# A change to a kernel

A Trainium2 kernel in raw Bass. Each change is traced through the code before it is run; then its result is given, and at the end why.

## The inputs

From the reference program:

~~~python
kernel_name = 'mk_metaformer_d2_conv_nchw512_r4_e0ccdc'
~~~

The reference program's inputs, by name, type and shape:

~~~text
x: float32 [16, 128, 24, 24]
L0_conv_codebook: float32 [1024]
L0_conv_bias: float32 [128]
L0_ffn_Wg: float32 [128, 8]
L0_ffn_W1: float32 [8, 128, 512]
L0_ffn_W2: float32 [8, 512, 128]
L1_conv_bias: float32 [128]
L1_conv_up_filter: float32 [12]
L1_conv_down_filter: float32 [12]
L1_ffn_router_w: float32 [128, 8]
L1_ffn_w1: float32 [8, 128, 256]
L1_ffn_w2: float32 [8, 256, 128]
L1_ffn_w3: float32 [8, 128, 256]
~~~

## The kernel

This version passes the check below. Parts that the changes do not touch are left out, as marked.

~~~python
from contextlib import ExitStack, contextmanager
import numpy as np
import concourse.bass as bass
from concourse import mybir
F32 = mybir.dt.float32
F32R = mybir.dt.float32r
BF16 = mybir.dt.bfloat16
I32 = mybir.dt.int32
U32 = mybir.dt.uint32
ALU = mybir.AluOpType
ACT = mybir.ActivationFunctionType
AX = mybir.AxisListType
P = 128
IMAGES, SIDE = 16, 24
PIXELS = SIDE * SIDE
TOKENS = IMAGES * PIXELS
TILES = TOKENS // P
EXPERTS = 8
FF = 512
BLOCKS = 2 * TILES + EXPERTS
TABLE = BLOCKS + 8
REGION = TOKENS + P
# ... lines 23 to 29 stand in the diff
LAST_P = (CGS - 1) * SIDE
TAPS, HALO = 7, 3
WPAD = SIDE + 2 * HALO
NW = SIDE * IMAGES
KLEN = TAPS * CP
WRING, NRING = 4, 3
ROWS = 5
TPX = ROWS * SIDE
QT = 5
IG = 4
IMAGE_GROUPS = IMAGES // IG
GROUPS = IMAGE_GROUPS * QT
NC = IG * P
CHOICES = 2 * IG
ANSWERS = GROUPS * TPX * CHOICES
# ... lines 45 to 47 left out
PPX = 2 * UP
N_UP = 2 * ROWS + 4
N_DOWN = 2 * ROWS
# ... lines 51 to 60 left out
def pixels(q):
    return (ROWS if q < QT - 1 else SIDE - ROWS * (QT - 1)) * SIDE
# ... lines 63 to 65 left out
def need(eng, sem, value, beat=None):
    if isinstance(value, int) and value <= 0:
        return
    eng.wait_ge(sem, value)
    if beat is not None:
        eng.sem_inc(beat, 1)
def last_user(n, ring, turn):
    return n - ring if n >= ring else max(m for m in range(turn) if m % ring == n) - turn
def groups(eng, step, between=None):
    for q in range(QT):
        step(0, q)
    if between is not None:
        between()
    with eng.Fori(1, IMAGE_GROUPS) as ig:
        for q in range(QT):
            step(ig, q)
def before(ig, q):
    if q:
        return ig, q - 1
    return None if isinstance(ig, int) and ig == 0 else (ig - 1, QT - 1)
class Chain:
    def __init__(self, eng, sem, base=0):
        self.eng, self.sem, self.base, self.n = eng, sem, base, 0
    def after(self, ins, beat=None):
        ins.then_inc(self.sem, 1)
        self.n += 1
        need(self.eng, self.sem, self.base + self.n, beat)
def conv0_phase(nc, io, r, xs, x):
    with ExitStack() as ctx:
        sb = lambda n, s, d=F32: ctx.enter_context(nc.sbuf_tensor(n, s, d))
        sem = ctx.enter_context(stage_semaphores(nc, ""))
        cen = sb("c0_cen", [P, NW, CIN])
        part, rstd = sb("c0_part", [P, NW]), sb("c0_rstd", [P, NW])
# ... lines 99 to 106 left out
        ps = [ctx.enter_context(nc.psum_tensor(f"c0_acc{i}", [P, 512], F32)) for i in range(4)]
        mean_w_in, consts_in, route_consts, blank_in = sem("c0_mean_w_in"), sem("c0_consts_in"), sem("c0_route_consts"), sem("c0_blank_in")
        x_in = [sem(f"c0_x_in{i}") for i in range(4)]
        w_in = [sem(f"c0_w_in{i}") for i in range(WRING)]
        (cleared, ones_set, summed, mean_ready, centred, squared, var_summed, var_ready, var_eps, std_ready, inverted, rstd_ready,
         before_ready) = (sem("c0_" + n) for n in ("cleared", "ones", "summed", "mean", "centred", "squared", "var_summed", "var",
                                                   "var_eps", "std", "inverted", "rstd", "before"))
        wh_ready, w_free, normed, ph_ready, split_ready, acc_ready, scaled, acc_free = (
            sem("c0_" + n) for n in ("wh", "w_free", "normed", "ph", "split", "acc", "scaled", "acc_free"))
# ... lines 116 to 119 left out
        def _(sp):
            for q in range(4):
                sp.dma_start(x[0:CP, quarter(q), :], io["xh"][:, quarter(q), :]).then_inc(x_in[q], 16)
            for i in range(CIN):
                if i >= WRING:
                    sp.wait_ge(w_free, i - WRING + 1)
                sp.dma_start(wring[0:CP, i % WRING, :], io["w0"][i]).then_inc(w_in[i % WRING], 16)
# ... lines 127 to 129 left out
        def _(pool):
# ... lines 131 to 133 left out
            nc.gpsimd.memset(nrm[:, :, :, HALO + SIDE:, :].rearrange("p s g w t -> p (s g) w t"), 0.0).then_inc(cleared, 1)
# ... lines 135 to 138 left out
            for i in range(CIN):
                if i >= NRING:
                    pool.wait_ge(split_ready, i - NRING + 1)
                nc.gpsimd.tensor_tensor(nrm[0:CP, i % NRING, :, HALO:HALO + SIDE, :].rearrange("p g w t -> p g (w t)"),
                                        cen[0:CP, :, i].rearrange("p (g n) -> p g n", g=IMAGE_GROUPS),
                                        rstd[0:CP, :].rearrange("p (g n) -> p g n", g=IMAGE_GROUPS), ALU.mult).then_inc(normed, 1)
        @block.scalar
        def _(act):
# ... lines 147 to 152 left out
            act.dma_start(r.iota8[:].rearrange("p a e -> p (a e)"), io["iota8"]).then_inc(route_consts, 16)
            act.dma_start(r.blank[:].rearrange("p e c -> p (e c)"), io["blank"]).then_inc(route_consts, 16)
            act.dma_start(xs[EXPERTS * REGION:, :], io["blank_rows"]).then_inc(blank_in, 16)
# ... lines 156 to 160 left out
            def high_w(i):
                act.wait_ge(w_in[i % WRING], 16 * (i // WRING + 1))
                if i >= 2:
                    act.wait_ge(acc_ready, i - 1)
                nc.scalar.activation(wh[0:CP, i % 2], wring[0:CP, i % WRING], ACT.Copy).then_inc(wh_ready, 1)
            def high_x(i):
                act.wait_ge(normed, i + 1)
                nc.scalar.activation(ph[0:CP, i % 2], nrm[0:CP, i % NRING], ACT.Copy).then_inc(ph_ready, 1)
            def scale_out(i):
                act.wait_ge(acc_ready, i + 1)
                acc = ps[i % 4][0:CP, 0:NW].rearrange("p (a b t) -> p a b t", b=2, t=IG)
                for odd in range(2):
                    ins = nc.scalar.activation(acc[:, :, odd, :], acc[:, :, odd, :], ACT.Identity, bias=bias[0:CP, i:i + 1],
                                               scale=osign[0:CP, (i + odd) % 2:(i + odd) % 2 + 1])
                ins.then_inc(scaled, 1)
# ... lines 176 to 178 left out
            nc.scalar.activation(rstd[0:CP], rstd[0:CP], ACT.Sqrt).then_inc(std_ready, 1)
# ... lines 180 to 193 left out
        def _(pe):
# ... lines 195 to 199 left out
            def variance(q):
                pe.wait_ge(var_summed, q + 1)
                nc.tensor.matmul(ps_stat[q][0:CP, Q:2 * Q], mean_w[0:CP], part[0:CP, quarter(q)], start=True, stop=True
                                 ).then_inc(var_ready, 1)
# ... lines 204 to 209 left out
            for i in range(CIN):
# ... lines 211 to 215 left out
                for n in range(3 * TAPS):
                    kw, (w, v) = n // 3, parts[n % 3]
                    ins = nc.tensor.matmul(ps[i % 4][0:CP, 0:NW], w[0:CP, h, kw * CP:(kw + 1) * CP], v[0:CP, h, :, kw:kw + SIDE, :].rearrange("p g w t -> p g (w t)"),
                                           start=n == 0, stop=n == 3 * TAPS - 1)
                ins.then_inc(acc_ready, 1)
        @block.vector
        def _(dve):
            def add_up(q):
                dve.wait_ge(x_in[q], 16)
                nc.vector.tensor_reduce(part[0:CP, quarter(q)], x[0:CP, quarter(q), :], AX.X, ALU.add).then_inc(summed, 1)
# ... lines 226 to 230 left out
            def sum_squares(q):
# ... lines 232 to 234 left out
                nc.vector.tensor_reduce(part[0:CP, quarter(q)], sq[0:CP, quarter(q), :], AX.X, ALU.add).then_inc(var_summed, 1)
            def add_eps(q):
                dve.wait_ge(var_ready, q + 1)
# ... lines 238 to 246 left out
            def add_out(i):
                dve.wait_ge(scaled, i + 1)
                nc.vector.tensor_tensor(x[0:CP, :, i], ps[i % 4][0:CP, 0:NW], x[0:CP, :, i], ALU.add).then_inc(acc_free, 1)
# ... lines 250 to 266 left out
            nc.vector.tensor_copy(r.before[:], before_f[:]).then_inc(before_ready, 1)
            dve.wait_ge(consts_in, 48)
            dve.wait_ge(std_ready, 1)
            nc.vector.reciprocal(rstd[0:CP], rstd[0:CP]).then_inc(inverted, 1)
            dve.wait_ge(inverted, 1)
            nc.vector.tensor_tensor(rstd[0:CP], rstd[0:CP], check[0:CP], ALU.mult).then_inc(rstd_ready, 1)
# ... lines 273 to 285 left out
class Routing:
    def __init__(self, nc, ctx):
        sb = lambda n, s, d=F32: ctx.enter_context(nc.sbuf_tensor(n, s, d))
        self.x = sb("x", [P, GROUPS, IG, P])
        self.ident = sb("ident", [P, P])
        self.before = sb("before", [P, P], BF16)
        self.ones = sb("ones", [P, P], BF16)
        self.blank = sb("blank", [P, EXPERTS, PAY])
        self.iota8 = sb("iota8", [P, CHOICES, EXPERTS])
        self.region = sb("region", [P, IG * EXPERTS])
        self.block_no = sb("block_no", [1, TABLE])
        self.dest = sb("dest", [P, GROUPS, CHOICES], I32)
        self.wg = sb("wg", [P, 2, EXPERTS])
        self.table = sb("table", [1, 2, TABLE], I32)
        self.gh = sb("gh", [P, N_UP * PPX], F32R)
        self.gl = sb("gl", [P, N_UP * PPX], F32R)
        self.down = sb("down", [P, N_DOWN * TPX])
class ExpertWeights:
    def __init__(self, nc, ctx, layer):
        sb = lambda n, d=F32: ctx.enter_context(nc.sbuf_tensor(f"{n}_{layer}", [P, EXPERTS * FF], d))
        self.w1h, self.w1l, self.w2 = sb("w1h", F32R), sb("w1l", F32R), sb("w2")
        self.w1f = self.w1l[:].bitcast(F32)
def weights_load(wt, eng, io, layer, w_in):
    k2 = FF // P if layer == 0 else FF // P // 2
    eng.dma_start(wt.w1f, io[f"w1_{layer}"].rearrange("p e f -> p (e f)")).then_inc(w_in, 16)
# ... lines 311 to 358 stand in the diff
        self.rank, self.prod = sb("rank", [P, IG * EXPERTS]), sb("prod", [P, IG, 2, EXPERTS])
        self.slot_f, self.slot = sb("slot_f", [P, CHOICES]), sb("slot", [P, QT, CHOICES], I32)
        self.count, self.tail_i = sb("count", [P, EXPERTS]), sb("tail_i", [1, EXPERTS], I32)
        self.nblk_i, self.nblk, self.upto = sb("nblk_i", [P, EXPERTS], I32), sb("nblk", [P, EXPERTS]), sb("upto", [P, EXPERTS])
        self.passed = sb("passed", [1, TABLE, EXPERTS])
        self.t_e, self.t_prev, self.t_j, self.t_f = (sb(f"tab{i}", [1, TABLE]) for i in range(4))
        self.ps_t, self.ps_l, self.ps_rank = ps("t"), ps("l"), ps("rank")
        self.scattered = [sem(f"scattered{q}") for q in range(QT)]
        (self.chain, self.pool_beat, self.xn_ready, self.turned, self.xnt_ready, self.logits_ready,
         self.picked_ready, self.gap_ready, self.exp_ready, self.rank_ready, self.slot_ready, self.counted,
         self.tail_ready, self.tails, self.cleared, self.dve_beat) = (
            sem(f"route_{n}") for n in ("chain", "pool_beat", "xn", "turned", "xnt", "logits", "picked", "gap", "exp",
                             "rank", "slot", "counted", "tail", "tails", "cleared", "dve_beat"))
def route_clear(ro, pool):
    ro.nc.gpsimd.memset(ro.xn[:], 0.0).then_inc(ro.cleared, 1)
    ro.nc.gpsimd.memset(ro.earlier[:], 0.0).then_inc(ro.cleared, 1)
def route_normalise(ro, dve, ig, q):
    px = pixels(q)
    if isinstance(ig, int) and ig == 0 and q == 0:
        dve.wait_ge(ro.cleared, 2)
    need(dve, ro.scattered[q], 16 * CHOICES * ig)
    ro.nc.vector.tensor_copy(
        ro.xn[0:px, q, :, :, DEST].bitcast(I32),
        ro.r.dest[0:px, bass.ds(QT * ig + q, 1), :].rearrange("p a (t k) -> p k (a t)", k=2))
    norm_apply(ro.norm, dve, ig, q, ro.xn[0:px, q, 0, :, 0:P],
                    ro.r.x[0:px, bass.ds(QT * ig + q, 1)].rearrange("p a t c -> p (a t) c"))
def route_copy_rows(ro, act, ig, q):
    px = pixels(q)
    need(act, ro.norm.applied, QT * ig + q + 1)
    ro.nc.scalar.activation(ro.xn[0:px, q, 1, :, 0:P], ro.xn[0:px, q, 0, :, 0:P], ACT.Copy).then_inc(ro.xn_ready, 1)
def route_turn(ro, pe, ig, q):
    px, g = pixels(q), QT * ig + q
    need(pe, ro.norm.applied, g + 1)
    need(pe, ro.xnt_ready, g)
    for t in range(IG):
        ins = ro.nc.tensor.transpose(ro.ps_t[:, t * P:t * P + px], ro.xn[0:px, q, 0, t, 0:P], ro.r.ident[0:px, 0:px])
    ins.then_inc(ro.turned, 1)
def route_copy_turned(ro, act, ig, q):
    px, g = pixels(q), QT * ig + q
    need(act, ro.turned, g + 1)
    need(act, ro.logits_ready, g)
    ro.nc.scalar.activation(ro.xnt[:, :, 0:px], ro.ps_t[:].rearrange("p (t x) -> p t x", x=P)[:, :, 0:px], ACT.Copy
                              ).then_inc(ro.xnt_ready, 1)
def route_logits(ro, pe, ig, q):
    px, g = pixels(q), QT * ig + q
    need(pe, ro.xnt_ready, g + 1)
    need(pe, ro.picked_ready, g)
    for t in range(IG):
        ins = ro.nc.tensor.matmul(ro.ps_l[0:px, t * EXPERTS:(t + 1) * EXPERTS], ro.xnt[:, t, 0:px],
                                    ro.r.wg[:, ro.layer, :], start=True, stop=True)
    ins.then_inc(ro.logits_ready, 1)
def route_pick(ro, dve, ig, q):
    nc, px, g = ro.nc, pixels(q), QT * ig + q
    ch = Chain(dve, ro.chain, (PICK_STEPS + PLACE_STEPS) * g)
    need(dve, ro.logits_ready, g + 1, ro.dve_beat)
    cols = lambda t: ro.ps_l[0:px, t * EXPERTS:(t + 1) * EXPERTS]
    for t in range(IG):
        ins = nc.vector.max(ro.top[0:px, t, :], cols(t))
    ch.after(ins, ro.dve_beat)
    for t in range(IG):
# ... lines 419 to 427 stand in the diff
                            ).then_inc(ro.chain, 1)
def route_exponent(ro, act, ig, q):
    px, g = pixels(q), QT * ig + q
    need(act, ro.gap_ready, g + 1)
    ro.nc.scalar.activation(ro.ex[0:px], ro.gap[0:px], ACT.Exp).then_inc(ro.exp_ready, 1)
def route_ranks(ro, pe, ig, q):
    nc, px, g = ro.nc, pixels(q), QT * ig + q
    need(pe, ro.picked_ready, g + 1)
    out = lambda t: ro.ps_rank[0:px, t * EXPERTS:IG * EXPERTS]
    nc.tensor.matmul(out(0), ro.r.before[0:px, 0:px], ro.picked[0:px].rearrange("p t e -> p (t e)"), start=True, stop=False)
    for t in range(IG - 1):
        nc.tensor.matmul(out(t + 1), ro.r.ones[0:px, 0:px],
                         ro.picked[0:px, t, :].unsqueeze(1).to_broadcast([px, IG - 1 - t, EXPERTS]), start=False, stop=False)
    nc.tensor.matmul(out(0), ro.r.ones[:, 0:px], ro.earlier[:].unsqueeze(1).to_broadcast([P, IG, EXPERTS]),
                     start=False, stop=True).then_inc(ro.rank_ready, 1)
def route_place(ro, dve, ig, q):
    nc, px, g = ro.nc, pixels(q), QT * ig + q
    ch = Chain(dve, ro.chain, (PICK_STEPS + PLACE_STEPS) * g + PICK_STEPS)
    need(dve, ro.exp_ready, g + 1)
    nc.vector.tensor_scalar(ro.den[0:px], ro.ex[0:px], 1.0, None, ALU.add)
    need(dve, ro.rank_ready, g + 1)
    need(dve, ro.chain, ch.base)
    nc.vector.tensor_tensor(ro.earlier[0:px], ro.earlier[0:px], ro.group_sum[0:px], ALU.add)
    ch.after(nc.vector.tensor_tensor(ro.rank[0:px], ro.ps_rank[0:px, 0:IG * EXPERTS], ro.r.region[0:px], ALU.add))
    nc.vector.reciprocal(ro.xn[0:px, q, 0, :, WEIGHT], ro.den[0:px])
    rank = ro.rank[0:px].rearrange("p (t e) -> p t e", e=EXPERTS).unsqueeze(2).to_broadcast([px, IG, 2, EXPERTS])
    ch.after(nc.vector.tensor_tensor(ro.prod[0:px], ro.onehot[0:px], rank, ALU.mult))
    nc.vector.tensor_tensor(ro.xn[0:px, q, 1, :, WEIGHT], ro.ex[0:px], ro.xn[0:px, q, 0, :, WEIGHT], ALU.mult)
    ch.after(nc.vector.tensor_reduce(ro.slot_f[0:px], ro.prod[0:px].rearrange("p t k e -> p (t k) e"), AX.X, ALU.add))
    need(dve, ro.scattered[q], 16 * CHOICES * ig)
    ch.after(nc.vector.tensor_copy(ro.slot[0:px, q], ro.slot_f[0:px]))
    dve.sem_inc(ro.slot_ready, 1)
def route_scatter(ro, pool, ig, q):
    px, g = pixels(q), QT * ig + q
    need(pool, ro.xn_ready, g + 1, ro.pool_beat)
    need(pool, ro.slot_ready, g + 1, ro.pool_beat)
    for t in range(IG):
        for k in range(2):
            c = 2 * t + k
            ro.nc.gpsimd.indirect_dma_start(ro.xs, bass.IndirectOffsetOnAxis(ap=ro.slot[0:px, q, c:c + 1], axis=0),
                                              ro.xn[0:px, q, k, t, :], None).then_inc(ro.scattered[q], 16)
def route_count_all(ro, pe):
    pe.wait_ge(ro.chain, (PICK_STEPS + PLACE_STEPS) * GROUPS)
    ro.nc.tensor.matmul(ro.ps_rank[:, 0:EXPERTS], ro.r.ones[:], ro.earlier[:], start=True, stop=True
                          ).then_inc(ro.counted, 1)
def route_make_table(ro, dve):
    nc, r = ro.nc, ro.r
    ch = Chain(dve, ro.chain, (PICK_STEPS + PLACE_STEPS) * GROUPS)
    dve.wait_ge(ro.counted, 1)
    ch.after(nc.vector.tensor_copy(ro.count[:], ro.ps_rank[:, 0:EXPERTS]))
    nc.vector.tensor_tensor(ro.tail_i[:], ro.count[0:1], r.region[0:1, 0:EXPERTS], ALU.add).then_inc(ro.tail_ready, 1)
# ... lines 479 to 489 left out
    ch.after(nc.vector.tensor_tensor(ro.passed[:], ro.passed[:], wide(ro.nblk), ALU.mult))
    ch.after(nc.vector.tensor_reduce(t_prev[:], ro.passed[:], AX.X, ALU.add))
    ch.after(nc.vector.tensor_tensor(t_j[:], r.block_no[:], t_prev[:], ALU.subtract))
    ch.after(nc.vector.tensor_scalar(t_j[:], t_j[:], float(P), None, ALU.mult))
    ch.after(nc.vector.scalar_tensor_tensor(t_f[:], t_e[:], float(REGION), t_j[:], ALU.mult, ALU.add))
    nc.vector.tensor_copy(r.table[:, 0, :], t_f[:])
    ch.after(nc.vector.tensor_scalar(t_e[:], t_e[:], float(EXPERTS - 1), None, ALU.min))
    n, shift = TABLE, 1
    while shift < 8:
        n -= shift
        ch.after(nc.vector.scalar_tensor_tensor(t_e[:, 0:n], t_e[:, shift:shift + n], float(EXPERTS ** shift), t_e[:, 0:n],
                                                ALU.mult, ALU.add))
        shift *= 2
    nc.vector.tensor_copy(r.table[:, 1, 0:n], t_e[:, 0:n])
def route_store_tails(ro, sp):
    sp.wait_ge(ro.tail_ready, 1)
    for e in range(EXPERTS):
        end = sp.value_load(ro.tail_i[0:1, e:e + 1], min_val=0, max_val=EXPERTS * REGION - P)
        sp.dma_start(ro.xs[bass.ds(end, P), :], ro.r.blank[:, e, :]).then_inc(ro.tails, 16)
    sp.wait_ge(ro.tails, 16 * EXPERTS)
def route_finish(ro, pool):
    for q in range(QT):
        pool.wait_ge(ro.scattered[q], 16 * CHOICES * IMAGE_GROUPS)
# ... lines 513 to 526 stand in the diff
                sp.dma_start(x1d[ig].rearrange("p w t c -> p (w t) c"), c0_x[0:CP, ig * SIDE * IG:(ig + 1) * SIDE * IG, :]
                             ).then_inc(x_out[ig], 16)
            def load(ig, q):
                if q == 0:
                    sp.wait_ge(x_out[ig], 16)
                if ig:
                    sp.wait_ge(ro.norm.applied, QT * (ig - 1) + q + 1)
                for row in range(pixels(q) // SIDE):
                    for cg in range(CGS):
                        cw = CIN if cg < CGS - 1 else LAST_CIN
                        sp.dma_start(r.x[row * SIDE:(row + 1) * SIDE, QT * ig + q, :, cg * CIN:cg * CIN + cw],
                                     x1d[ig, cg * SIDE + ROWS * q + row, :, :, 0:cw]).then_inc(x_in[q], 16)
            def load_weights():
                for dst, name in ((fa, "up_a"), (fb, "up_b"), (r.down, "down_a"), (down_b, "down_b")):
                    sp.dma_start(dst[:], io[name].rearrange("p m k -> p (m k)")).then_inc(factors_in, 16)
                weights_load(wt, sp, io, 0, w_in)
            for q in range(QT):
                load(0, q)
            load_weights()
            for ig in range(1, IMAGE_GROUPS):
                for q in range(QT):
                    load(ig, q)
# ... lines 549 to 606 stand in the diff
    with ExitStack() as ctx:
        sb = lambda n, s, d=F32: ctx.enter_context(nc.sbuf_tensor(f"e{layer}_{n}", s, d))
        sem = ctx.enter_context(stage_semaphores(nc, f"e{layer}_"))
        ps = lambda n: [ctx.enter_context(nc.psum_tensor(f"e{layer}_ps_{n}{i}", [P, 512], F32)) for i in range(2)]
        U, AHEAD = 8, 7
        xg = sb("xg", [P, U, PAY])
        dest, weight = sb("dest", [P, U], I32), sb("weight", [P, U])
        xh, xl = sb("xh", [P, 2, P], F32R), sb("xl", [P, 2, P], F32R)
        gate = sb("gate", [P, 2, FF // 2]) if layer else None
        h, ht, y = sb("h", [P, 2, HID]), sb("ht", [P, 2, HID]), sb("y", [P, U, P])
        ps_x, ps_h, ps_ht, ps_y = ps("x"), ps("h"), ps("ht"), ps("y")
        x_in = [sem(f"x_in{s}") for s in range(U)]
        stored = [sem(f"stored{s}") for s in range(U)]
        x_turned, x_split, h_ready, gated, hid_ready, h_turned, ht_ready, y_done, y_ready, hi_done, pool_beat = (
            sem(n) for n in ("x_turned", "x_split", "h_ready", "gated", "hid_ready", "h_turned", "ht_ready", "y_done",
# ... lines 622 to 624 left out
        def steps(eng, step):
            for s in range(U):
                step(0, s, True)
# ... lines 628 to 631 left out
        def _(sp):
            row = lambda b: sp.value_load(r.table[0:1, 0, bass.ds(b, 1)], min_val=0, max_val=EXPERTS * REGION + (SPARE - 1) * P)
            def load(b, slot, again):
# ... lines 635 to 637 left out
                sp.dma_start(xg[:, slot, :], xs[bass.ds(start, P), :]).then_inc(x_in[slot], 16)
            for s in range(AHEAD):
                load(s, s, False)
            def step(it, s, first):
                b = U * it + s
                load(b + AHEAD, (s + AHEAD) % U, not first or s + AHEAD >= U)
            steps(sp, step)
            for s in range(U):
                sp.wait_ge(x_in[s], 16 * (STEPS + (1 if s < AHEAD else 0)))
        @block.gpsimd
        def _(pool):
            def step(it, s, first):
                pool.wait_ge(y_ready, U * it + s + 1)
                pool.sem_inc(pool_beat, 1)
                nc.gpsimd.indirect_dma_start(ys, bass.IndirectOffsetOnAxis(ap=dest[:, s:s + 1], axis=0),
                                             y[:, s, :], None).then_inc(stored[s], 16)
# ... lines 654 to 657 left out
        def _(pe):
# ... lines 659 to 662 left out
            def turn_x(b, s, turn_no, early):
                pe.wait_ge(x_in[s % U], 16 * (turn_no + 1))
# ... lines 665 to 676 left out
            def turn_h(b, s, early):
# ... lines 678 to 680 left out
                for c in range(chunks):
                    ins = nc.tensor.transpose(ps_ht[s % 2][:, c * P:(c + 1) * P], h[:, s % 2, c * P:(c + 1) * P], r.ident[:])
                ins.then_inc(h_turned, 1)
            def second_product(b, s, w, early):
# ... lines 685 to 687 left out
                for c in range(chunks):
                    ins = nc.tensor.matmul(ps_y[s % 2][:, 0:P], ht[:, s % 2, c * P:(c + 1) * P],
                                           wt.w2[:, bass.ds(w + c * P, P)], start=c == 0, stop=c == chunks - 1)
                ins.then_inc(y_done, 1)
# ... lines 692 to 700 left out
            def step(it, s, first):
                b = U * it + s
                turn_h(b, s, first and s < 2)
                turn_x(b + 3, s + 3, it + (1 if s + 3 >= U else 0), False)
                if s == 0:
                    begin = 1 if first else 0
                    experts = experts_from(0 if first else b - 1)
                    for n in range(8):
                        w[begin + n] = weights_of(experts, n)
                if not (first and s == 0):
                    second_product(b - 1, s - 1, w[s], first and s < 3)
                first_product(b + 2, s + 2, w[s + 3], False)
                if s == 3:
                    begin = 9 if first else 8
                    experts = experts_from(8 if first else b + 4)
                    for n in range(begin, U + 3):
                        w[n] = weights_of(experts, n - begin)
# ... lines 718 to 720 left out
        def _(act):
# ... lines 722 to 738 left out
            def step(it, s, first):
                b = U * it + s
                if not (first and s == 0):
                    answer(b - 1, s - 1)
                activate(b + 2, s + 2, False)
# ... lines 744 to 746 left out
        def _(dve):
# ... lines 748 to 772 left out
            def step(it, s, first):
                b = U * it + s
                dve.wait_ge(h_turned, b + 1)
                if not (first and s < 2):
                    dve.wait_ge(y_done, b - 1)
                nc.vector.tensor_copy(ht[:, s % 2, :], ps_ht[s % 2][:, 0:HID]).then_inc(ht_ready, 1)
                if layer:
                    gate_product(b + 1, s + 1, first and s == 0)
                split(b + 3, s + 3, it + (s + 3) // U, False)
# ... lines 782 to 784 left out
class Answers:
    def __init__(self, nc, ctx, sem, r, ys, ring):
        self.nc, self.r, self.ring = nc, r, ring
        self.places = ys[0:ANSWERS].rearrange("(g p n) c -> p g (n c)", p=TPX, n=CHOICES)
        self.y = ctx.enter_context(nc.sbuf_tensor(f"answers_{ring}", [P, ring, IG, 2, P], F32))
        self.y_in = [sem(f"y_in{i}") for i in range(ring)]
        self.half, self.added, self.beat = sem("half"), sem("added"), sem("add_beat")
def answers_load(an, sp, ig, q):
    px, s = pixels(q), q % an.ring
    need(sp, an.added, QT * ig + last_user(q, an.ring, QT) + 1)
    sp.dma_start(an.y[0:px, s].rearrange("p t k c -> p (t k c)"),
                 an.places[0:px, bass.ds(QT * ig + q, 1), :].rearrange("p a n -> p (a n)")).then_inc(an.y_in[s], 16)
def answers_add(an, eng, vector, ig, q):
    px, s, g = pixels(q), q % an.ring, QT * ig + q
# ... lines 799 to 801 left out
    vector.tensor_tensor(x, x, an.y[0:px, s, :, 0, :], ALU.add).then_inc(an.half, 1)
    need(eng, an.half, g + 1, an.beat)
    vector.tensor_tensor(x, x, an.y[0:px, s, :, 1, :], ALU.add).then_inc(an.added, 1)
def conv1_phase(nc, io, r, wt, xs, ys):
    with ExitStack() as ctx:
        sb = lambda n, s, d=F32: ctx.enter_context(nc.sbuf_tensor(f"c1_{n}", s, d))
        sem = ctx.enter_context(stage_semaphores(nc, "c1_"))
        ro = Router(nc, ctx, sem, r, 1, xs)
        an = Answers(nc, ctx, sem, r, ys, 2)
        lnc = Norm(nc, ctx, sem, "lnc", 1e-6)
        R = 10
# ... lines 813 to 815 left out
        ps_y = [ctx.enter_context(nc.psum_tensor(f"c1_py{i}", [P, 512], F32)) for i in range(2)]
        ps_z = [ctx.enter_context(nc.psum_tensor(f"c1_pz{i}", [P, 512], F32)) for i in range(3)]
        (xf_clear, bias_in, bias_high, bias_split, xh_ready, xl_ready, y_raw, y_copied, y_leaky, y_clip, down_done,
         z_added, w_in, w_split) = (
            sem(n) for n in ("xf_clear", "bias_in", "bias_high", "bias_split", "xh", "xl", "y_raw", "y_copied", "y_leaky", "y_clip",
# ... lines 821 to 826 left out
        DOWN = [last_pair(q) + LAG for q in range(QT)]
        after = lambda n: [s + n for s in DOWN]
# ... lines 829 to 860 left out
        def _(pool):
            nc.gpsimd.memset(xf[:], 0.0).then_inc(xf_clear, 1)
            def add(ig, q):
# ... lines 864 to 879 left out
        def _(pe):
            def three(out, wcols, k, mv_h, mv_l, start, stop):
                for n, (w, v) in enumerate(((r.gl, mv_h), (r.gh, mv_l), (r.gh, mv_h))):
                    ins = nc.tensor.matmul(out, w[0:k, wcols], v, start=start and n == 0, stop=stop and n == 2)
                return ins
            def up(ig, p):
# ... lines 886 to 894 left out
                for j, (m, k, q) in enumerate(parts):
                    ins = three(ps_y[p % 2][0:PPX, :], up_w(m), k, xh[0:k, q, :], xl[0:k, q, :], j == 0, j == len(parts) - 1)
                ins.then_inc(y_raw, 1)
            def down(ig, p):
                need(pe, y_clip, PAIRS * ig + p + 1)
                t, rho = divmod(p, ROWS)
                for q, m in ((t - 1, ROWS + rho), (t, rho)):
# ... lines 902 to 906 left out
                    ins = nc.tensor.matmul(ps_z[q % 3][0:rows, :], r.down[0:PPX, m * TPX:m * TPX + rows], c[0:PPX, p % R, :],
                                           start=p == ROWS * q, stop=p == last_pair(q))
                ins.then_inc(down_done, 1)
            def step(it, n):
                for ig, p in pair(it, n):
                    up(ig, p)
                for ig, q in due(it, n, after(7)):
                    route_logits(ro, pe, ig, q)
                for ig, q in due(it, n, after(9)):
                    route_ranks(ro, pe, ig, q)
                for ig, p in pair(it, n - LAG):
                    down(ig, p)
                for ig, q in due(it, n, after(4)):
                    route_turn(ro, pe, ig, q)
# ... lines 921 to 924 left out
        def _(act):
            act.wait_ge(bias_in, 32)
            for q in range(QT):
                ins = nc.scalar.activation(xh[:, q], xf[:, 0], ACT.Copy)
            ins.then_inc(bias_high, 1)
            def high_x(ig, q):
# ... lines 931 to 933 left out
                nc.scalar.activation(xh[0:px, q], xf[0:px, q % 2], ACT.Copy).then_inc(xh_ready, 1)
            def copy_y(ig, p):
                need(act, y_raw, PAIRS * ig + p + 1)
                need(act, y_leaky, PAIRS * ig + last_user(p, 2, PAIRS) + 1)
                nc.scalar.activation(a[0:PPX, p % 2, :], ps_y[p % 2][0:PPX, :], ACT.Copy).then_inc(y_copied, 1)
            def step(it, n):
                for ig, p in pair(it, n):
                    copy_y(ig, p)
                for ig, q in due(it, n, HIGH):
                    high_x(ig, q)
                for ig, q in due(it, n, ROOT):
                    norm_root(lnc, act, ig, q)
                for ig, q in due(it, n, after(2)):
                    norm_root(ro.norm, act, ig, q)
                for ig, q in due(it, n, after(4)):
                    route_copy_rows(ro, act, ig, q)
                for ig, q in due(it, n, after(5)):
                    route_copy_turned(ro, act, ig, q)
                for ig, q in due(it, n, after(8)):
                    route_exponent(ro, act, ig, q)
            turns(act, step)
            act.wait_ge(w_in, 32)
            nc.scalar.activation(wt.w1h[:], wt.w1f, ACT.Copy).then_inc(w_split, 1)
        @block.vector
        def _(dve):
            dve.wait_ge(bias_high, 1)
            for q in range(QT):
                ins = nc.vector.tensor_tensor(xl[:, q], xf[:, 0], xh[:, q].bitcast(F32), ALU.subtract)
# ... lines 962 to 994 left out
            def step(it, n):
                for ig, p in pair(it, n):
                    leaky(ig, p)
                for ig, q in due(it, n, SCALE):
                    norm_scale(lnc, dve, ig, q)
                    normalise(ig, q)
                for ig, q in due(it, n, after(3)):
                    norm_scale(ro.norm, dve, ig, q)
                    route_normalise(ro, dve, ig, q)
                for ig, q in due(it, n, SPLIT):
                    low_x(ig, q)
                for ig, q in due(it, n, MEASURE):
                    measure(ig, q)
                for ig, q in due(it, n, after(1)):
                    sum_z(ig, q)
                for ig, q in due(it, n, after(7)):
                    route_pick(ro, dve, ig, q)
                for ig, q in due(it, n, after(9)):
                    route_place(ro, dve, ig, q)
# ... lines 1014 to 1017 left out
def combine_phase(nc, r, ys, out):
    with ExitStack() as ctx:
        sem = ctx.enter_context(stage_semaphores(nc, "m_"))
# ... lines 1021 to 1037 left out
def host_layouts(a):
# ... lines 1039 to 1086 left out
    fa, fb = np.zeros((P, N_UP, PPX), f32), np.zeros((P, N_UP, PPX), f32)
# ... lines 1088 to 1099 left out
    fa, fb = np.zeros((P, N_DOWN, TPX), f32), np.zeros((P, N_DOWN, TPX), f32)
# ... lines 1101 to 1107 left out
def metaformer(nc, io, out):
    dram = lambda n, rows, cols: nc.dram_tensor(n, (rows, cols), F32).ap()
    x1 = nc.dram_tensor("x1", (IMAGE_GROUPS, CP, SIDE, IG, CIN), F32).ap()
    xs, ys = dram("routed", EXPERTS * REGION + SPARE * P, PAY), dram("answers", ANSWERS + (EXPERTS + SPARE) * P, P)
    with ExitStack() as ctx:
        r = Routing(nc, ctx)
        with ExitStack() as inner:
            x = inner.enter_context(nc.sbuf_tensor("c0_x", [P, NW, CIN], F32))
            conv0_phase(nc, io, r, xs, x)
            wt = ExpertWeights(nc, inner, 0)
            route0_phase(nc, io, r, wt, xs, x, x1)
            expert_phase(nc, r, wt, 0, xs, ys)
        with ExitStack() as inner:
            wt = ExpertWeights(nc, inner, 1)
# ... lines 1122 to 1134 left out
~~~

## The check

Each version is built for the chip and then run in the instruction-level simulator with its race detector on. The run must end, and the outputs must be finite and agree with the reference within bounds. A version can fail by a data race, a semaphore race, a deadlock, NaN or inf, wrong values, a read of memory that it has not written, or a refusal by the build. The simulator fills memory that was never written with NaN and refuses most reads of bytes that still belong to an earlier tile. The race detector takes semaphore waits and drains, with what follows from them, as order. Queue order serves between TensorE's matmuls and transposes, except in the row-tile case below; on another engine it does not order a compute instruction's write after an earlier compute instruction's read, whatever the distance. It also counts as data races, when nothing orders them, two engines on one PSUM bank and 32-partition quadrant, reads included; two matmuls from different row tiles of one tiling mode into one bank and quadrant; and two Pool instructions in which different Q7 cores both read or both write the same 16 partitions, the cores being counted from each operand's start partition. A wait on an engine's compute instruction covers its earlier compute instructions. Most reads of SBUF or PSUM bytes last written under another tensor's name are refused, padding included.

## Change 1, to the kernel above

~~~diff
--- before.py
+++ after.py
@@ -23,7 +23,7 @@
 SPARE = TABLE - 2 * TILES
 PAY = 132
 DEST, WEIGHT = P, P + 1
-NORM_STEPS, PICK_STEPS, PLACE_STEPS = 3, 6, 4
+NORM_STEPS, PICK_STEPS, PLACE_STEPS = 2, 5, 4
 CGS, CIN = 5, 26
 CP = CGS * SIDE
 LAST_CIN = P - CIN * (CGS - 1)
@@ -311,48 +311,52 @@
     eng.dma_start(wt.w2[:].rearrange("p (e k) -> p e k", e=EXPERTS)[:, :, 0:k2 * P],
                   io[f"w2_{layer}"].rearrange("p e c d -> p e (c d)")).then_inc(w_in, 16)
 class Norm:
-    def __init__(self, nc, ctx, sem, name, eps):
+    def __init__(self, nc, ctx, sem, name, eps, ring=1):
         sb = lambda n, s: ctx.enter_context(nc.sbuf_tensor(f"{name}_{n}", s, F32))
-        self.nc, self.eps = nc, eps
-        self.stats, self.mv = sb("stats", [P, IG, 6]), sb("mv", [P, IG, 2])
-        self.rstd = sb("rstd", [P, IG])
-        self.chain, self.beat = sem(f"{name}_chain"), sem(f"{name}_beat")
+        self.nc, self.eps, self.ring = nc, eps, ring
+        self.stats, self.mv = sb("stats", [P, IG, 6]), sb("mv", [P, ring, IG, 2])
+        self.rstd = sb("rstd", [P, ring, IG])
+        self.chain, self.beat, self.inverted = sem(f"{name}_chain"), sem(f"{name}_beat"), sem(f"{name}_inverted")
         self.var_ready, self.std_ready, self.applied = (sem(f"{name}_{n}") for n in ("var", "std", "applied"))
+def norm_slot(m, g):
+    return g % m.ring if m.ring > 1 else 0
 def norm_measure(m, dve, ig, q, x):
     nc, px, g = m.nc, pixels(q), QT * ig + q
+    i = norm_slot(m, g)
     ch = Chain(dve, m.chain, NORM_STEPS * g)
     for t in range(IG):
         ins = nc.vector.bn_stats(m.stats[0:px, t, :], x[:, t, :])
     ch.after(ins, m.beat)
     for t in range(IG):
-        ins = nc.vector.bn_aggr(m.mv[0:px, t, :], m.stats[0:px, t, :])
+        ins = nc.vector.bn_aggr(m.mv[0:px, i, t, :], m.stats[0:px, t, :])
     ch.after(ins)
-    nc.vector.tensor_scalar(m.rstd[0:px], m.mv[0:px, :, 1], m.eps, None, ALU.add).then_inc(m.var_ready, 1)
+    nc.vector.tensor_scalar(m.rstd[0:px, i], m.mv[0:px, i, :, 1], m.eps, None, ALU.add).then_inc(m.var_ready, 1)
 def norm_root(m, act, ig, q):
-    px = pixels(q)
+    px, i = pixels(q), norm_slot(m, QT * ig + q)
     need(act, m.var_ready, QT * ig + q + 1)
-    m.nc.scalar.activation(m.rstd[0:px], m.rstd[0:px], ACT.Sqrt).then_inc(m.std_ready, 1)
+    m.nc.scalar.activation(m.rstd[0:px, i], m.rstd[0:px, i], ACT.Sqrt).then_inc(m.std_ready, 1)
 def norm_scale(m, dve, ig, q):
     nc, px, g = m.nc, pixels(q), QT * ig + q
-    ch = Chain(dve, m.chain, NORM_STEPS * g + 2)
+    i = norm_slot(m, g)
     need(dve, m.std_ready, g + 1)
-    ch.after(nc.vector.reciprocal(m.rstd[0:px], m.rstd[0:px]))
+    nc.vector.reciprocal(m.rstd[0:px, i], m.rstd[0:px, i]).then_inc(m.inverted, 1)
+    need(dve, m.inverted, g + 1)
 def norm_apply(m, dve, ig, q, out, x):
-    px = pixels(q)
+    px, i = pixels(q), norm_slot(m, QT * ig + q)
     for t in range(IG):
-        ins = m.nc.vector.tensor_scalar(out[:, t, :], x[:, t, :], m.mv[0:px, t, 0:1], m.rstd[0:px, t:t + 1],
+        ins = m.nc.vector.tensor_scalar(out[:, t, :], x[:, t, :], m.mv[0:px, i, t, 0:1], m.rstd[0:px, i, t:t + 1],
                                            ALU.subtract, ALU.mult)
     ins.then_inc(m.applied, 1)
 class Router:
-    def __init__(self, nc, ctx, sem, r, layer, xs):
+    def __init__(self, nc, ctx, sem, r, layer, xs, norm_ring=1):
         sb = lambda n, s, d=F32: ctx.enter_context(nc.sbuf_tensor(f"r{layer}_{n}", s, d))
         ps = lambda n: ctx.enter_context(nc.psum_tensor(f"r{layer}_ps_{n}", [P, 512], F32))
         self.nc, self.r, self.layer, self.xs = nc, r, layer, xs
-        self.norm = Norm(nc, ctx, sem, f"ln{layer}", 1e-5)
+        self.norm = Norm(nc, ctx, sem, f"ln{layer}", 1e-5, norm_ring)
         self.xn = sb("xn", [P, QT, 2, IG, PAY])
         self.xnt = sb("xnt", [P, IG, P])
         self.top, self.top_at = sb("top", [P, IG, 8]), sb("top_at", [P, IG, 8], U32)
-        self.at, self.gap, self.ex, self.den = sb("at", [P, CHOICES]), sb("gap", [P, IG]), sb("ex", [P, IG]), sb("den", [P, IG])
+        self.gap, self.ex, self.den = sb("gap", [P, IG]), sb("ex", [P, IG]), sb("den", [P, IG])
         self.onehot, self.picked = sb("onehot", [P, IG, 2, EXPERTS]), sb("picked", [P, IG, EXPERTS], BF16)
         self.earlier = sb("earlier", [P, EXPERTS], BF16)
         self.group_sum = sb("group_sum", [P, EXPERTS])
@@ -419,9 +423,8 @@
         ins = nc.vector.max_index(ro.top_at[0:px, t, :], ro.top[0:px, t, :], cols(t))
     nc.vector.tensor_tensor(ro.gap[0:px], ro.top[0:px, :, 1], ro.top[0:px, :, 0], ALU.subtract).then_inc(ro.gap_ready, 1)
     ch.after(ins)
-    ch.after(nc.vector.tensor_copy(ro.at[0:px].rearrange("p (t k) -> p t k", k=2), ro.top_at[0:px, :, 0:2]))
-    ch.after(nc.vector.tensor_tensor(ro.onehot[0:px].rearrange("p t k e -> p (t k) e"), ro.r.iota8[0:px],
-                                     ro.at[0:px].unsqueeze(2).to_broadcast([px, CHOICES, EXPERTS]), ALU.is_equal))
+    ch.after(nc.vector.tensor_tensor(ro.onehot[0:px], ro.r.iota8[0:px].rearrange("p (t k) e -> p t k e", k=2),
+                                     ro.top_at[0:px, :, 0:2].unsqueeze(3).to_broadcast([px, IG, 2, EXPERTS]), ALU.is_equal))
     ch.after(nc.vector.tensor_tensor(ro.picked[0:px], ro.onehot[0:px, :, 0, :], ro.onehot[0:px, :, 1, :], ALU.add))
     dve.sem_inc(ro.picked_ready, 1)
     nc.vector.tensor_reduce(ro.group_sum[0:px], ro.picked[0:px].rearrange("p t e -> p e t"), AX.X, ALU.add
@@ -513,14 +516,17 @@
 def route0_phase(nc, io, r, wt, xs, c0_x, x1d):
     with ExitStack() as ctx:
         sem = ctx.enter_context(stage_semaphores(nc, "r0_"))
-        ro = Router(nc, ctx, sem, r, 0, xs)
+        ro = Router(nc, ctx, sem, r, 0, xs, 2)
         fa, fb = (ctx.enter_context(nc.sbuf_tensor(n, [P, N_UP * PPX], F32)) for n in ("factor_a", "factor_b"))
         down_b = ctx.enter_context(nc.sbuf_tensor("down_b", [P, N_DOWN * TPX], F32))
         x_in = [sem(f"x_in{q}") for q in range(QT)]
         x_out = [sem(f"x_out{ig}") for ig in range(IMAGE_GROUPS)]
         w_in, w_split, factors_in, g_ready, gh_ready = (sem(n) for n in ("w_in", "w_split", "factors_in", "g", "gh"))
         block = ctx.enter_context(nc.Block())
-        LAST = (IMAGE_GROUPS - 1, QT - 1)
+        APPLY, LOGITS, PICK, PLACE = 1, 2, 3, 4
+        WEIGHTS_AT = 12
+        def lagged(n, lag):
+            return [divmod(n - lag, QT)] if 0 <= n - lag < GROUPS else []
         @block.sync
         def _(sp):
             for ig in range(IMAGE_GROUPS):
@@ -549,58 +555,59 @@
             route_store_tails(ro, sp)
         @block.scalar
         def _(act):
-            def step(ig, q):
-                last = before(ig, q)
-                norm_root(ro.norm, act, ig, q)
-                if last:
-                    route_exponent(ro, act, *last)
-                route_copy_rows(ro, act, ig, q)
-                route_copy_turned(ro, act, ig, q)
-            groups(act, step)
-            route_exponent(ro, act, *LAST)
-            act.wait_ge(w_in, 32)
-            nc.scalar.activation(wt.w1h[:], wt.w1f, ACT.Copy).then_inc(w_split, 1)
-            act.wait_ge(g_ready, 1)
-            nc.scalar.activation(r.gh[:], fa[:], ACT.Copy).then_inc(gh_ready, 1)
+            for n in range(GROUPS + PLACE):
+                for ig, q in lagged(n, 0):
+                    norm_root(ro.norm, act, ig, q)
+                for ig, q in lagged(n, APPLY):
+                    route_copy_rows(ro, act, ig, q)
+                    route_copy_turned(ro, act, ig, q)
+                for ig, q in lagged(n, PICK):
+                    route_exponent(ro, act, ig, q)
+                if n == WEIGHTS_AT:
+                    act.wait_ge(w_in, 32)
+                    nc.scalar.activation(wt.w1h[:], wt.w1f, ACT.Copy).then_inc(w_split, 1)
+                if n == WEIGHTS_AT + 1:
+                    act.wait_ge(g_ready, 1)
+                    nc.scalar.activation(r.gh[:], fa[:], ACT.Copy).then_inc(gh_ready, 1)
         @block.gpsimd
         def _(pool):
             route_clear(ro, pool)
-            groups(pool, lambda ig, q: route_scatter(ro, pool, ig, q))
+            for n in range(GROUPS):
+                route_scatter(ro, pool, *divmod(n, QT))
             route_finish(ro, pool)
         @block.tensor
         def _(pe):
-            def step(ig, q):
-                last = before(ig, q)
-                if last:
-                    route_ranks(ro, pe, *last)
-                route_turn(ro, pe, ig, q)
-                route_logits(ro, pe, ig, q)
-            groups(pe, step)
-            route_ranks(ro, pe, *LAST)
+            for n in range(GROUPS + PLACE):
+                for ig, q in lagged(n, APPLY):
+                    route_turn(ro, pe, ig, q)
+                for ig, q in lagged(n, LOGITS):
+                    route_logits(ro, pe, ig, q)
+                for ig, q in lagged(n, PICK):
+                    route_ranks(ro, pe, ig, q)
             route_count_all(ro, pe)
         @block.vector
         def _(dve):
-            def step(ig, q):
-                last = before(ig, q)
-                need(dve, x_in[q], 16 * CGS * (pixels(q) // SIDE) * (ig + 1), ro.norm.beat)
-                norm_measure(ro.norm, dve, ig, q, r.x[0:pixels(q), bass.ds(QT * ig + q, 1)].rearrange("p a t c -> p (a t) c"))
-                if last:
-                    route_pick(ro, dve, *last)
-                norm_scale(ro.norm, dve, ig, q)
-                route_normalise(ro, dve, ig, q)
-                if last:
-                    route_place(ro, dve, *last)
-            groups(dve, step)
-            route_pick(ro, dve, *LAST)
-            dve.wait_ge(factors_in, 64)
-            nc.vector.scalar_tensor_tensor(fa[:], fa[:], 4.0, fb[:], ALU.mult, ALU.mult).then_inc(g_ready, 1)
-            route_place(ro, dve, *LAST)
+            for n in range(GROUPS + PLACE):
+                for ig, q in lagged(n, 0):
+                    need(dve, x_in[q], 16 * CGS * (pixels(q) // SIDE) * (ig + 1), ro.norm.beat)
+                    norm_measure(ro.norm, dve, ig, q, r.x[0:pixels(q), QT * ig + q])
+                for ig, q in lagged(n, APPLY):
+                    norm_scale(ro.norm, dve, ig, q)
+                    route_normalise(ro, dve, ig, q)
+                for ig, q in lagged(n, PLACE):
+                    route_place(ro, dve, ig, q)
+                for ig, q in lagged(n, PICK):
+                    route_pick(ro, dve, ig, q)
+                if n == WEIGHTS_AT:
+                    dve.wait_ge(w_split, 1)
+                    nc.vector.tensor_tensor(wt.w1l[:], wt.w1f, wt.w1h[:].bitcast(F32), ALU.subtract)
+                    dve.wait_ge(factors_in, 64)
+                    nc.vector.scalar_tensor_tensor(fa[:], fa[:], 4.0, fb[:], ALU.mult, ALU.mult).then_inc(g_ready, 1)
+                    nc.vector.tensor_tensor(r.down[:], r.down[:], down_b[:], ALU.mult)
+                if n == WEIGHTS_AT + 2:
+                    dve.wait_ge(gh_ready, 1)
+                    nc.vector.tensor_tensor(r.gl[:], fa[:], r.gh[:].bitcast(F32), ALU.subtract)
             route_make_table(ro, dve)
-            nc.vector.tensor_tensor(r.down[:], r.down[:], down_b[:], ALU.mult)
-            dve.wait_ge(gh_ready, 1)
-            nc.vector.tensor_tensor(r.gl[:], fa[:], r.gh[:].bitcast(F32), ALU.subtract)
-            dve.wait_ge(w_split, 1)
-            nc.vector.tensor_tensor(wt.w1l[:], wt.w1f, wt.w1h[:].bitcast(F32), ALU.subtract)
 def expert_phase(nc, r, wt, layer, xs, ys):
     chunks = FF // P if layer == 0 else FF // P // 2
     HID = chunks * P
~~~

### Trace

1. The diff, in order.
 - Constants: `NORM_STEPS` 3→2, `PICK_STEPS` 6→5.
 - `Norm`: gains `ring`; `mv` and `rstd` get a slot dimension; there is a new semaphore `inverted`, and `norm_slot` picks the slot.
 - `norm_scale`: waits on `inverted` instead of `chain`.
 - `Router`: gains `norm_ring`; buffer `at` is removed.
 - `route_pick`: compares `iota8` with `top_at` (U32) directly.
 - `route0_phase`: ring 2, lags 1 to 4, loops unrolled over n in 0..23. Weight and factor work moves to n = 12, 13 and 14.

2. Step counts. `norm_measure` calls `ch.after` twice, so `chain` goes 2g→2g+2, matching `NORM_STEPS = 2`. `norm_scale` adds one to `inverted` and waits for g+1. In `route_pick`, max, max_index, onehot, picked and the `group_sum` increment make 5. `route_place` has rank, prod, slot_f and slot, making 4. Over 20 groups that is 180, the value `route_count_all` waits for.

3. Does the lagged order keep `route_pick`'s base 9g true? With `PICK = 3` and `PLACE = 4`, DVE turn 3 runs pick(0): chain 0→5. Turn 4 runs place(0) first (waits 5, ends at 9), then pick(1) with base 9. Turn 12 runs place(8) (77→81) and pick(9) (81→86). Turn 22 runs place(18), pick(19); turn 23 runs place(19), ending at 180. Listing place before pick inside the turn is what makes the bases agree. In the conv1 phase, picks are at `after(7)` and places at `after(9)`; that order is not altered by the diff.

4. Can the engines wait on each other in turn n? DVE: measure(n), scale and normalise(n-1), place(n-4), pick(n-3). ACT: root(n), copies(n-1), exponent(n-3). PE: turn(n-1), logits(n-2), ranks(n-3).
 - scale(n-1) needs root(n-1), in ACT turn n-1.
 - place(n-4) needs exponent(n-4) and ranks(n-4), both in turn n-1.
 - pick(n-3) needs logits(n-3), in PE turn n-1.
 - PE logits(n-2) needs `picked_ready` n-2, which pick(n-3) supplies in DVE turn n without any ACT work of turn n.
 - ACT copy_turned(n-1) needs turn(n-1) and logits(n-2), both PE turn n.
 - normalise(n-1) with ig ≥ 1 needs the scatter of n-6, released by place(n-6) in turn n-2.
 Every edge points backward or forms no loop.

5. SP loads: load(1,0) waits `applied` 1 (DVE turn 1) and is needed by measure(5). load(2,0) waits `applied` 6 (turn 6) and is needed by measure(10). No cycle. An `x_in[q]` wait for ig precedes its apply, which releases the next load on that semaphore, so increments of two loads are not mixed.

6. The weight block. At n = 12 DVE waits `w_split`. ACT reaches it after copy_turned(11) and exponent(9), which need DVE's apply(11) and pick(9). Both stand above the block in DVE turn 12, and PE logits(10) needs pick(9) too. ACT's `w_in` wait is fed by `load_weights`, which is issued after load(0,4) and before any `applied` wait. `w1l` overwrites `w1f` in place: ACT's read is ordered by `w_split`, which also carries the DMA. `fa` is ordered by `factors_in` 64; ACT turn 13 waits `g_ready`; DVE turn 14 waits `gh_ready`, which closes DVE's own write of `fa` before `gl` reads it. `r.down` and `down_b` sit under the same wait of 64.

7. Norm slots. measure(2) rewrites `mv` slot 0, which apply(0) read on DVE in turn 1, when no place or pick followed. Queue order alone is insufficient. `ch.after(ins, m.beat)` after `bn_stats` of group 2 waits for an instruction issued after apply(0), thus covering it, before `bn_aggr` writes. `stats` is rewritten after the wait on the previous `bn_aggr`. `rstd` slot 0 is rewritten after the same two waits; ACT's Sqrt of group 0 was already awaited through `std_ready`. With ring 1 (conv1) `norm_slot` gives constant 0, and the same `bn_stats` wait covers the previous apply.

8. Shared routing buffers, in turn g+3.
 - `gap`, `ex`: pick(g) overwrites `gap` after place(g-1) waited `exp_ready`; exponent(g) overwrites `ex` after `gap_ready`, which covers place(g-1)'s reads.
 - `picked`: PE's ranks(g-1) read is closed by place(g-1)'s `rank_ready` wait.
 - `earlier`: ranks(g) waits `picked_ready` g+1, raised after place(g-1)'s addition completed; place(g) adds only after `rank_ready`.
 - `onehot`, `top`, `top_at`: later chain waits of the previous group cover their readers.
 - `group_sum`: written in pick(g), read after `need(dve, ro.chain, ch.base)`.

9. PSUM. `ps_l`: logits(g) waits `picked_ready` g, after DVE's reads. `ps_t`: turn(g) waits `xnt_ready` g. `ps_rank`: ranks(g) follows pick(g), hence place(g-1)'s read. Separate full-bank tensors keep the three apart. `xn[q]` is rewritten five groups later behind `scattered[q]`; that scatter waited `slot_ready`, which follows ranks and so the transposes, and `xn_ready`.

10. The new operand. `top_at[0:px, :, 0:2].unsqueeze(3)` has free steps 8, 1, 0 with shape [4, 2, 8]: three free dimensions, as `prod` already uses in `route_place`. `iota8` is split contiguously to match. Is U32 beside F32 harmful for `is_equal`? The Trainium skill's VectorE page says integer operands are converted to FP32 and exact below 2^24; indices are 0 to 7. Its outcome equals the removed copy's. `top_at` was awaited by `ch.after(ins)` on `max_index`. The `gap` operation issued in between reads only `top`, already awaited.

11. Indexing: `r.x[0:pixels(q), QT * ig + q]` with a plain integer yields [px, 4, 128], which `x[:, t, :]` takes. `LAST` has no remaining printed use. SBUF grows by tens of bytes per partition for `mv` and `rstd`, less the removed `at`. The conv1 DVE helpers are left out, so any direct use there of `mv` or `at` cannot be checked.

12. Weighing: no fault was met. The riskiest new access is the reuse of `mv` slot n%2 by `bn_aggr` after apply(n-2), closed by `ch.after(ins, m.beat)`; next is the chain base under interleaving, closed by place preceding pick with lags 4 and 3. The version is expected to pass; what remains is the mixed-dtype compare and the unprinted lines.

Verdict before the run: it passes the check (chance of passing: 87 in 100).

### Result

The version passed the check.

## Why change 1 passed

A near version deadlocked:

~~~text
DeadlockException: Deadlock detected!
simulate(): machine quiescent with 18 timeline(s) still parked — deadlock:
  Core 0: DVE waits for an instruction of its own.
  The program has branches, so an instruction said to be still to come may never run.
  Core 0: DVE is stuck at I-3010 (EventSemaphore, just before kernel.py:328): r0_ln0_chain (Sem100) is 3 and must be >= 4. DVE 
~~~

From that version to this one (the hunks that bear on the fault; one other is left out):

~~~diff
--- before.py
+++ after.py
@@ -24,5 +24,5 @@
 PAY = 132
 DEST, WEIGHT = P, P + 1
-NORM_STEPS, PICK_STEPS, PLACE_STEPS = 3, 5, 4
+NORM_STEPS, PICK_STEPS, PLACE_STEPS = 2, 5, 4
 CGS, CIN = 5, 26
 CP = CGS * SIDE
@@ -312,13 +312,16 @@
                   io[f"w2_{layer}"].rearrange("p e c d -> p e (c d)")).then_inc(w_in, 16)
 class Norm:
-    def __init__(self, nc, ctx, sem, name, eps):
+    def __init__(self, nc, ctx, sem, name, eps, ring=1):
         sb = lambda n, s: ctx.enter_context(nc.sbuf_tensor(f"{name}_{n}", s, F32))
-        self.nc, self.eps = nc, eps
-        self.stats, self.mv = sb("stats", [P, IG, 6]), sb("mv", [P, IG, 2])
-        self.rstd = sb("rstd", [P, IG])
-        self.chain, self.beat = sem(f"{name}_chain"), sem(f"{name}_beat")
+        self.nc, self.eps, self.ring = nc, eps, ring
+        self.stats, self.mv = sb("stats", [P, IG, 6]), sb("mv", [P, ring, IG, 2])
+        self.rstd = sb("rstd", [P, ring, IG])
+        self.chain, self.beat, self.inverted = sem(f"{name}_chain"), sem(f"{name}_beat"), sem(f"{name}_inverted")
         self.var_ready, self.std_ready, self.applied = (sem(f"{name}_{n}") for n in ("var", "std", "applied"))
+def norm_slot(m, g):
+    return g % m.ring if m.ring > 1 else 0
 def norm_measure(m, dve, ig, q, x):
     nc, px, g = m.nc, pixels(q), QT * ig + q
+    i = norm_slot(m, g)
     ch = Chain(dve, m.chain, NORM_STEPS * g)
     for t in range(IG):
@@ -326,28 +329,29 @@
     ch.after(ins, m.beat)
     for t in range(IG):
-        ins = nc.vector.bn_aggr(m.mv[0:px, t, :], m.stats[0:px, t, :])
+        ins = nc.vector.bn_aggr(m.mv[0:px, i, t, :], m.stats[0:px, t, :])
     ch.after(ins)
-    nc.vector.tensor_scalar(m.rstd[0:px], m.mv[0:px, :, 1], m.eps, None, ALU.add).then_inc(m.var_ready, 1)
+    nc.vector.tensor_scalar(m.rstd[0:px, i], m.mv[0:px, i, :, 1], m.eps, None, ALU.add).then_inc(m.var_ready, 1)
 def norm_root(m, act, ig, q):
-    px = pixels(q)
+    px, i = pixels(q), norm_slot(m, QT * ig + q)
     need(act, m.var_ready, QT * ig + q + 1)
-    m.nc.scalar.activation(m.rstd[0:px], m.rstd[0:px], ACT.Sqrt).then_inc(m.std_ready, 1)
+    m.nc.scalar.activation(m.rstd[0:px, i], m.rstd[0:px, i], ACT.Sqrt).then_inc(m.std_ready, 1)
 def norm_scale(m, dve, ig, q):
     nc, px, g = m.nc, pixels(q), QT * ig + q
-    ch = Chain(dve, m.chain, NORM_STEPS * g + 2)
+    i = norm_slot(m, g)
     need(dve, m.std_ready, g + 1)
-    ch.after(nc.vector.reciprocal(m.rstd[0:px], m.rstd[0:px]))
+    nc.vector.reciprocal(m.rstd[0:px, i], m.rstd[0:px, i]).then_inc(m.inverted, 1)
+    need(dve, m.inverted, g + 1)
 def norm_apply(m, dve, ig, q, out, x):
-    px = pixels(q)
+    px, i = pixels(q), norm_slot(m, QT * ig + q)
     for t in range(IG):
-        ins = m.nc.vector.tensor_scalar(out[:, t, :], x[:, t, :], m.mv[0:px, t, 0:1], m.rstd[0:px, t:t + 1],
+        ins = m.nc.vector.tensor_scalar(out[:, t, :], x[:, t, :], m.mv[0:px, i, t, 0:1], m.rstd[0:px, i, t:t + 1],
                                            ALU.subtract, ALU.mult)
     ins.then_inc(m.applied, 1)
 class Router:
-    def __init__(self, nc, ctx, sem, r, layer, xs):
+    def __init__(self, nc, ctx, sem, r, layer, xs, norm_ring=1):
         sb = lambda n, s, d=F32: ctx.enter_context(nc.sbuf_tensor(f"r{layer}_{n}", s, d))
         ps = lambda n: ctx.enter_context(nc.psum_tensor(f"r{layer}_ps_{n}", [P, 512], F32))
         self.nc, self.r, self.layer, self.xs = nc, r, layer, xs
-        self.norm = Norm(nc, ctx, sem, f"ln{layer}", 1e-5)
+        self.norm = Norm(nc, ctx, sem, f"ln{layer}", 1e-5, norm_ring)
         self.xn = sb("xn", [P, QT, 2, IG, PAY])
         self.xnt = sb("xnt", [P, IG, P])
~~~

The place most easily broken is the `Norm` chain once `route0_phase` runs `norm_measure` of group n before `norm_scale` of group n-1. `Chain` waits on an absolute value, `self.base + self.n`, so each base must equal the increments already issued on that semaphore.

The near version has `NORM_STEPS` 3: two increments in `norm_measure` and a third in `norm_scale`, whose base is `NORM_STEPS * g + 2`. In turn 0, `norm_measure` raises `r0_ln0_chain` to 2. In turn 1, `norm_measure` of group 1 starts from base 3; its `bn_stats` raises the semaphore to 3, and `ch.after(ins, m.beat)` waits for 4. The missing increment is the reciprocal of group 0, which stands later on DVE behind that wait. The message shows this: 3, "must be >= 4", "DVE waits for an instruction of its own".

Here the reciprocal increments its own semaphore, `.then_inc(m.inverted, 1)`, waited at g + 1. Only `norm_measure` raises the chain, twice per group, and `NORM_STEPS` is 2: group 1 has base 2 and waits 3, then 4.

The passing kernel before the change kept 3 because its printed `route0_phase` step ran measure and scale of one group before measuring the next. The rule comes from the code; the message gives the values.

The trace in hindsight. Step 2 decided it: `chain` goes from 2g to 2g+2 in `norm_measure`, and `norm_scale` counts on `inverted`, so the new order cannot upset the base. It did not say what the old shared count would have done in turn 1, and the chain base that step 12 ranks behind the `mv` slot is that of the routing chain of `route_pick` and `route_place`, not that of the `Norm` chain. Step 11 rests on left-out `conv1_phase` lines for direct uses of `mv` or `at`. Under the checker, the run settles that doubt and the U32 operand beside F32 in `ALU.is_equal` of step 10; neither says anything about the chip.

To carry over. When a software pipeline reorders steps that share one counting semaphore with absolute wait values, recount each step's base in the new issue order. A step moved past another group's step needs its own semaphore, or a base that matches the new order.
